# A change to a kernel

A Trainium2 kernel in raw Bass. Each change is traced through the code before it is run; then its result is given, and at the end why.

## The inputs

The reference program's inputs, by name, type and shape:

~~~text
x: float32 [8, 256, 128]
ctx_1024: float32 [8, 256, 128]
mask_BxS2_bf1: bool [8, 256]
L0_xattn_w_q: float32 [128, 128]
L0_xattn_w_k: float32 [128, 128]
L0_xattn_w_v: float32 [128, 128]
L0_xattn_w_o: float32 [128, 128]
L0_ffn_w_gate: int32 [384, 128]
L0_ffn_w_up: int32 [384, 128]
L0_ffn_w_down: int32 [128, 384]
~~~

## The kernel

This version passes the check below. Parts that the changes do not touch are left out, as marked.

~~~python
from contextlib import ExitStack
import concourse.bass as bass
from concourse import mybir
F32 = mybir.dt.float32
BF16 = mybir.dt.bfloat16
I32 = mybir.dt.int32
U8 = mybir.dt.uint8
ALU = mybir.AluOpType
ACT = mybir.ActivationFunctionType
AX = mybir.AxisListType
P = 128
HEADS = 16
DK = 8
PARTS = 3
PRODUCTS = 6
Q_GROUPS = ((2, 1, 3), (1, 4, 2), (0, 1, 1))
K_GROUPS = ((0, 1, 3), (3, 2, 2), (4, 1, 1))
SPREAD = DK * PRODUCTS
MASK_ROW = SPREAD
SHIFT_ROW = MASK_ROW + 1
MAX_ROWS = MASK_ROW + 1
ROWS = SHIFT_ROW + 2
HALF_ROWS = 64
RING = 16
LANES = 4
QUADS = HEADS // LANES
VCOLS = 32
V_RING = 4
WEIGHT_SCALE = 1.0 / 127.0
EPS = 1e-5
ONES_PAIR = 1.0 + 0x3F80 / 2.0**23
def build(nc, x, ctxT, mask, wkq_in, wvo_in, wff_in, out):
    _, B, TT, D = x.shape
    S = TT * P
    HALF = HEADS // 2
    CH = 3
    LAST = B - 1
    SCALE = float(DK) ** -0.5
    with ExitStack() as ctx:
        def sb(name, shape, dt):
            return ctx.enter_context(nc.sbuf_tensor(name, shape, dt))
        def bank(name):
            return ctx.enter_context(nc.psum_tensor(name, [P, 512], F32))
        def sem(name):
            return ctx.enter_context(nc.semaphore(name))
        score_bank = [bank(f"score_bank{i}") for i in range(2)]
        max_bank = [bank(f"max_bank{i}") for i in range(2)]
        pv_bank, post_bank, ffn_bank, prep_bank = (bank(f"{n}_bank") for n in ("pv", "post", "ffn", "prep"))
        k_rows = [nc.dram_tensor(f"k_rows{b}", [SPREAD, HEADS * S], BF16, kind="Internal") for b in range(B)]
        q_rows = [nc.dram_tensor(f"q_rows{b}", [SPREAD, HEADS * S], BF16, kind="Internal") for b in range(B)]
        ident = sb("ident", [P, P], F32)
        ident_bf = sb("ident_bf", [P, P], BF16)
        minus_half = sb("minus_half", [P, B * TT], F32)
        wkq = sb("wkq", [P, 2, D], F32)
        wvo = sb("wvo", [P, 2, D], F32)
        wff_int = sb("wff_int", [P, CH * 3, P], I32)
        wff = sb("wff", [P, CH * 3, P], F32)
        mask_u8 = sb("mask_u8", [B, S], U8)
        mask_f = sb("mask_f", [B, S], F32)
        mask_bias = sb("mask_bias", [B, S], BF16)
        x_all = sb("x_all", [P, B, TT, D], F32)
        ctx_all = sb("ctx_all", [P, B, S], F32)
        x1 = sb("x1", [P, B, TT, D], F32)
        y = sb("y", [P, B, TT, D], F32)
        q_ops = [sb(f"q_ops{i}", [P, HEADS, S], BF16) for i in range(2)]
        k_ops = [sb(f"k_ops{i}", [P, HEADS, S], BF16) for i in range(2)]
        v_ops = [sb(f"v_ops{i}", [P, TT, HEADS // 2, 2, VCOLS], F32) for i in range(V_RING)]
        kq_f = sb("kq_f", [P, 2 * S], F32)
        kq_rest = sb("kq_rest", [P, 2 * S], F32)
# ... lines 70 to 75 left out
        xn1_t = sb("xn1_t", [P, S], F32)
# ... lines 77 to 82 left out
        neg_max = sb("neg_max", [P, 2, TT, HEADS], F32)
# ... lines 84 to 94 left out
        ctx_in = [sem(f"ctx_in{i}") for i in range(4)]
        wkq_loaded, wvo_loaded, wff_loaded, mask_loaded = (sem(f"{w}_loaded") for w in ("wkq", "wvo", "wff", "mask"))
        k_bounced = [sem(f"k_bounced{b}") for b in range(B)]
        q_bounced = [sem(f"q_bounced{b}") for b in range(B)]
        k_spread = [sem(f"k_spread{b}") for b in range(B)]
        q_spread = [sem(f"q_spread{b}") for b in range(B)]
        shift_spread = [[sem(f"shift_spread{b}_{g}") for g in range(2)] for b in range(B)]
        stored = sem("stored")
        ident_zero, ident_ready, consts_ready = sem("ident_zero"), sem("ident_ready"), sem("consts_ready")
        q_filled, k_filled = [sem(f"q_filled{i}") for i in range(2)], [sem(f"k_filled{i}") for i in range(2)]
        v_zero, v_filled = sem("v_zero"), sem("v_filled")
        mask_sub, mask_ready = sem("mask_sub"), sem("mask_ready")
        table_loaded, wff_ready = sem("table_loaded"), sem("wff_ready")
        k_proj, q_proj, kq_proj, v_proj = sem("k_proj"), sem("q_proj"), sem("kq_proj"), sem("v_proj")
        xn1_turned, xn2_turned = sem("xn1_turned"), sem("xn2_turned")
        scores_ready, max_scores_ready = sem("scores_ready"), sem("max_scores_ready")
# ... lines 111 to 114 left out
        k_part1, k_part2, q_part1, q_part2 = (sem(n) for n in ("k_part1", "k_part2", "q_part1", "q_part2"))
        kq_copied = sem("kq_copied")
        xn1_t_ready, xn2_t_ready, attn_t_ready = sem("xn1_t_ready"), sem("xn2_t_ready"), sem("attn_t_ready")
        v_ready, max_t_ready, tanh_ready = sem("v_ready"), sem("max_t_ready"), sem("tanh_ready")
        max_done = sem("max_done")
        stats1_done, moments1_done, var1_done = sem("stats1_done"), sem("moments1_done"), sem("var1_done")
        stats2_done, moments2_done, var2_done = sem("stats2_done"), sem("moments2_done"), sem("var2_done")
        k_rest, k0_part3, q_rest, q0_part3 = (sem(n) for n in ("k_rest", "k0_part3", "q_rest", "q0_part3"))
        recip_done, attn_done, x1_done = sem("recip_done"), sem("attn_done"), sem("x1_done")
        gated_done, hidden_done, y_done = sem("gated_done"), sem("hidden_done"), sem("y_done")
        rstd1_done, xn1_done, rstd2_done, xn2_done = (sem(n) for n in ("rstd1_done", "xn1_done", "rstd2_done",
                                                                       "xn2_done"))
        part1_done, rest_done, part2_done, part3_done = (sem(n) for n in ("part1_done", "rest_done", "part2_done",
                                                                          "part3_done"))
        k1_part3, q1_part3 = sem("k1_part3"), sem("q1_part3")
        max_part1, max_part2 = sem("max_part1"), sem("max_part2")
        block = ctx.enter_context(nc.Block())
        def rows(ops, b, n):
            first = HALF_ROWS * (b % 2)
            return ops[(b // 2) % 2][first:first + n]
        def x_wait(eng, b):
            eng.wait_ge(x_in[min(b, 2)], 16)
        def ctx_wait(eng, b):
            eng.wait_ge(ctx_in[(0, 1, 2, 2, 3, 3, 3, 3)[b]], 16)
        def from_dram(eng, b, side):
            dram, ops, wrote, landed = ((q_rows, q_ops, q_bounced, q_spread), (k_rows, k_ops, k_bounced, k_spread))[side]
            eng.wait_ge(wrote[b], 16 * PARTS)
            if b >= 4:
                eng.wait_ge(scores_ready, HEADS * (b - 3))
            eng.dma_start(rows(ops, b, SPREAD).rearrange("r h s -> r (h s)"), dram[b].ap()).then_inc(landed[b], 16)
        def spread_mask(eng, b):
            first = HALF_ROWS * (b % 2) + MASK_ROW
            eng.dma_start(k_ops[(b // 2) % 2][first:first + 1],
                          mask_bias[b:b + 1, :].rearrange("o (n s) -> o n s", n=1).broadcast_to([1, HEADS, S]))\
                .then_inc(k_spread[b], 16)
        @block.sync
        def _(sp):
            def to_dram(b, side, part):
                dram, groups, landed = ((q_rows, Q_GROUPS, q_bounced), (k_rows, K_GROUPS, k_bounced))[side]
                first, stride, n = groups[part]
                of = kq_parts[:, b % 2, part, S * (1 - side):S * (2 - side)]
                to = dram[b].ap()
                row = HEADS * S
                sp.dma_start(bass.AP(to.tensor, first * DK * row, [(S, P), (stride * DK * row, n), (1, S)]),
                             bass.AP(of.tensor, of.offset, [of.ap[0], (0, n), of.ap[1]])).then_inc(landed[b], 16)
            def spread_shift(b, g):
                first = HALF_ROWS * (b % 2) + SHIFT_ROW
                sp.wait_ge(max_t_ready, 2 * b + g + 1)
                sp.dma_start(q_ops[(b // 2) % 2][first:first + 2, HALF * g:HALF * (g + 1)], max_t[g][:, :])\
                    .then_inc(shift_spread[b][g], 16)
            def store(b):
                sp.wait_ge(y_done, b + 1)
                sp.dma_start(out[:, b], y[:, b]).then_inc(stored, 16)
            sp.dma_start(ctx_all[:, 0], ctxT[:, 0]).then_inc(ctx_in[0], 16)
            sp.dma_start(x_all[:, 0], x[:, 0]).then_inc(x_in[0], 16)
            sp.dma_start(x_all[:, 1], x[:, 1]).then_inc(x_in[1], 16)
            sp.dma_start(ctx_all[:, 1], ctxT[:, 1]).then_inc(ctx_in[1], 16)
            sp.dma_start(x_all[:, 2:B], x[:, 2:B]).then_inc(x_in[2], 16)
            for part, done in enumerate((k_part1, k_part2, k0_part3)):
                sp.wait_ge(done, 1)
                to_dram(0, 1, part)
            for part, done in enumerate((q_part1, q_part2, q0_part3)):
                sp.wait_ge(done, 1)
                to_dram(0, 0, part)
            sp.wait_ge(q_filled[0], 1)
            from_dram(sp, 0, 0)
            sp.dma_start(ctx_all[:, 2:4], ctxT[:, 2:4]).then_inc(ctx_in[2], 16)
            for part, done in enumerate((k_part1, k_part2, k1_part3)):
                sp.wait_ge(done, 1 if part == 2 else 2)
                to_dram(1, 1, part)
            for part, done in enumerate((q_part1, q_part2, q1_part3)):
                sp.wait_ge(done, 1 if part == 2 else 2)
                to_dram(1, 0, part)
            sp.wait_ge(k_filled[0], 1)
            from_dram(sp, 1, 1)
            spread_mask(sp, 1)
            from_dram(sp, 1, 0)
            sp.dma_start(wff_int[:, :, :], wff_in).then_inc(wff_loaded, 16)
            spread_shift(0, 0)
            sp.dma_start(ctx_all[:, 4:B], ctxT[:, 4:B]).then_inc(ctx_in[3], 16)
            for b in range(B):
                spread_shift(b, 1)
                if b + 2 < B:
                    for side in (1, 0):
                        for part, done in enumerate((part1_done, part2_done, part3_done)):
# ... lines 200 to 203 left out
                if b + 2 < B:
                    if b == 0:
                        sp.wait_ge(k_filled[1], 1)
                        sp.wait_ge(q_filled[1], 1)
                    from_dram(sp, b + 2, 1)
                    spread_mask(sp, b + 2)
# ... lines 210 to 214 left out
            sp.wait_ge(stored, 16 * B)
        @block.tensor
        def _(pe):
            def scores(b, k, t):
                n = HEADS * b + k
                if t == 0:
                    if k % HALF == 0:
                        pe.wait_ge(shift_spread[b][k // HALF], 16)
                    if n >= 2:
                        pe.wait_ge(probs_ready, n - 1)
                mm = pe.matmul(score_bank[k % 2][:, t * S:(t + 1) * S], rows(k_ops, b, ROWS)[:, k, t * P:(t + 1) * P],
                               rows(q_ops, b, ROWS)[:, k, :], start=True, stop=True)
                if t == TT - 1:
                    mm.then_inc(scores_ready, 1)
            def max_scores(b, k, t):
                n = HEADS * b + k
                if t == 0:
                    if k == 0:
                        pe.wait_ge(k_spread[b], 32)
                        pe.wait_ge(q_spread[b], 16)
                    if n >= 2:
                        pe.wait_ge(max_done, n - 1)
                mm = pe.matmul(max_bank[k % 2][:, t * S:(t + 1) * S],
                               rows(q_ops, b, MAX_ROWS)[:, k, t * P:(t + 1) * P],
                               rows(k_ops, b, MAX_ROWS)[:, k, :], start=True, stop=True)
                if t == TT - 1:
                    mm.then_inc(max_scores_ready, 1)
            def turn_xn1(b, to):
                pe.wait_ge(xn1_done, b + 1)
                for t in range(TT):
                    mm = pe.transpose(to[:, t * P:(t + 1) * P], xn1[:, t], ident[:, :])
                mm.then_inc(xn1_turned, 1)
            def project_k(b, to):
                ctx_wait(pe, b)
                return pe.matmul(to, wkq[:, 0], ctx_all[:, b], start=True, stop=True)
            def project_q(b, to):
                pe.wait_ge(xn1_t_ready, b + 1)
                return pe.matmul(to, wkq[:, 1], xn1_t[:, :], start=True, stop=True)
            def project_v(b, to):
                for t in range(TT):
                    mm = pe.matmul(to[:, t * P:(t + 1) * P], ctx_all[:, b, t * P:(t + 1) * P], wvo[:, 0],
                                   start=True, stop=True)
                mm.then_inc(v_proj, 1)
            def turn_max(b, g, to):
                pe.wait_ge(max_part2, 2 * b + g + 1)
                turned = to[:, :].bitcast(BF16)
                for t in range(TT):
                    mm = pe.transpose(turned[0:2 * HALF, t * P:(t + 1) * P],
                                      max_parts[:, g, t].rearrange("p i h -> p (i h)"), ident_bf[:, :])
                mm.then_inc(max_turned, 1)
            def times_v(b, quad):
                pe.wait_ge(probs_ready, HEADS * b + LANES * (quad + 1))
# ... lines 267 to 290 left out
            def turn_attn(b):
                pe.wait_ge(attn_done, b + 1)
                for t in range(TT):
                    mm = pe.transpose(post_bank[:, t * P:(t + 1) * P],
                                      attn[:, t].rearrange("p g l s d -> p (g l s d)"), ident[:, :])
                mm.then_inc(attn_turned, 1)
# ... lines 297 to 302 left out
            def turn_xn2(b):
                pe.wait_ge(xn2_done, b + 1)
                for t in range(TT):
                    mm = pe.transpose(post_bank[:, t * P:(t + 1) * P], xn2[:, t], ident[:, :])
                mm.then_inc(xn2_turned, 1)
            def project_gate(b, c, to):
                pe.wait_ge(xn2_t_ready, b + 1)
                pe.matmul(to[:, 0:S], wff[:, 2 * c], xn2_t[:, :], start=True, stop=True)
            def project_up(b, c, to):
                pe.matmul(to[:, S:2 * S], wff[:, 2 * c + 1], xn2_t[:, :], start=True, stop=True).then_inc(gate_up, 1)
            def project_gate_up(b, c, to):
                project_gate(b, c, to)
                project_up(b, c, to)
            def project_down(b, t, to):
                pe.wait_ge(hidden_done, CH * (b + 1))
                for c in range(CH):
                    mm = pe.matmul(to[:, t * P:(t + 1) * P], hidden[:, c, t * P:(t + 1) * P], wff[:, 2 * CH + c],
                                   start=c == 0, stop=c == CH - 1)
                if t == TT - 1:
                    mm.then_inc(down_done, 1)
            def both(b, k):
                for n in (k, k + 1):
                    for t in range(TT):
                        scores(b, n, t)
                        if b < LAST:
                            max_scores(b + 1, n, t)
            def keep_warm(n, to):
                for _ in range(n):
                    pe.matmul(to[:, 0:P], ident_bf[:, :], ident_bf[:, :], start=True, stop=True)
            def max_head(b, k):
                for t in range(TT):
                    max_scores(b, k, t)
            pe.wait_ge(ident_ready, 2)
            keep_warm(18, pv_bank)
            pe.wait_ge(wkq_loaded, 16)
            project_k(0, score_bank[0][:, 0:S]).then_inc(k_proj, 1)
            project_k(1, max_bank[0][:, 0:S]).then_inc(k_proj, 1)
            keep_warm(16, pv_bank)
            turn_xn1(0, score_bank[1])
            keep_warm(6, pv_bank)
            project_q(0, ffn_bank[:, 0:S]).then_inc(q_proj, 1)
            pe.wait_ge(wvo_loaded, 16)
            project_v(0, post_bank)
            turn_xn1(1, prep_bank)
            keep_warm(6, pv_bank)
            project_q(1, score_bank[1][:, 0:S]).then_inc(q_proj, 1)
            pe.wait_ge(v_ready, 1)
            project_v(1, post_bank)
            keep_warm(40, pv_bank)
            pe.wait_ge(k_rest, 2)
            for k in range(HEADS):
                max_head(0, k)
                keep_warm(4, pv_bank)
                if k == 8:
                    turn_xn1(2, prep_bank)
                if k == 10:
                    pe.wait_ge(v_ready, 2)
                    turn_max(0, 0, post_bank)
                if k == 12:
                    pe.wait_ge(xn1_t_ready, 3)
                    project_k(2, prep_bank[:, 0:S])
                    project_q(2, prep_bank[:, S:2 * S]).then_inc(kq_proj, 1)
            pe.wait_ge(q_rest, 2)
            for b in range(LAST):
                prep = b + 3 < B
                both(b, 0)
                if b >= 2:
                    turn_xn2(b - 2)
                if b == 0:
                    pe.wait_ge(kq_copied, 1)
                elif b + 2 < B:
                    pe.wait_ge(v_ready, b + 3)
                else:
                    pe.wait_ge(max_t_ready, 2 * b + 1)
                turn_max(b, 1, prep_bank)
                if b >= 1:
                    times_v(b - 1, 3)
# ... lines 380 to 390 left out
                if b == 0:
                    pe.wait_ge(v_ready, 3)
                    turn_xn1(3, prep_bank)
                if b >= 1:
# ... lines 395 to 482 left out
        def _(act):
            def exp(b, k):
                n = HEADS * b + k
                if k % LANES == 0 and n >= RING:
                    act.wait_ge(pv_done, n // LANES - RING // LANES + 1)
                act.wait_ge(scores_ready, n + 1)
                act.activation(probs[:, k % RING].rearrange("p t s -> p (t s)"), score_bank[k % 2][:, :], ACT.Exp,
                               scale=SCALE).then_inc(probs_ready, 1)
            def copy_max_t(b, g, of):
                act.wait_ge(max_turned, 2 * b + g + 1)
                if b:
                    act.wait_ge(shift_spread[b - 1][g], 16)
                act.activation(max_t[g][:, :], of[:, :].bitcast(BF16)[0:2 * HALF, 0:S], ACT.Copy)\
                    .then_inc(max_t_ready, 1)
# ... lines 497 to 502 left out
            def copy_attn_t(b):
                act.wait_ge(attn_turned, b + 1)
                if b:
                    act.wait_ge(attn_proj, b)
                act.activation(attn_t[:, :], post_bank[:, 0:S], ACT.Copy).then_inc(attn_t_ready, 1)
            def copy_xn1_t(b, of):
                act.wait_ge(xn1_turned, b + 1)
                if b:
                    if b <= 2:
                        act.wait_ge(q_proj, b)
                    else:
                        act.wait_ge(kq_proj, b - 2)
                act.activation(xn1_t[:, :], of[:, 0:S], ACT.Copy).then_inc(xn1_t_ready, 1)
            def copy_xn2_t(b):
                act.wait_ge(xn2_turned, b + 1)
                if b:
                    act.wait_ge(gate_up, CH * b)
                act.activation(xn2_t[:, :], post_bank[:, 0:S], ACT.Copy).then_inc(xn2_t_ready, 1)
            def copy_kq(b):
                act.wait_ge(kq_proj, b - 1)
                if b > 2:
                    act.wait_ge(rest_done, b - 2)
                act.activation(kq_f[:, :], prep_bank[:, :], ACT.Copy).then_inc(kq_copied, 1)
            def part1(b, part, proj, of, lo, done):
                act.wait_ge(proj, b + 1)
                act.activation(kq_parts[:, b, part, lo:lo + S], of, ACT.Copy).then_inc(done, 1)
            def place_v(b, of):
                act.wait_ge(v_proj, b + 1)
                if b < V_RING:
                    act.wait_ge(v_filled, b + 1)
                else:
                    act.wait_ge(pv_done, QUADS * (b - V_RING + 1))
                to = v_ops[b % V_RING][:, :, :, :, :]
                act.activation(bass.AP(to.tensor, to.offset, [to.ap[0], (2 * VCOLS, TT * HEADS // 2), (VCOLS + DK, 2),
                                                              (1, DK)]),
                               of[:, 0:TT * D].rearrange("p (n s d) -> p n s d", s=2, d=DK), ACT.Copy)\
                    .then_inc(v_ready, 1)
            def gate_tanh(b, c, of):
                n = CH * b + c
                act.wait_ge(gate_up, n + 1)
                if n >= 2:
                    act.wait_ge(gated_done, n - 1)
                act.activation(tanh[:, n % 2], of[:, 0:S], ACT.Tanh, scale=0.5 * WEIGHT_SCALE).then_inc(tanh_ready, 1)
            act.dma_start(wkq[:, :, :], wkq_in).then_inc(wkq_loaded, 16)
            act.dma_start(wvo[:, :, :], wvo_in).then_inc(wvo_loaded, 16)
            act.dma_start(mask_u8[:, :], mask).then_inc(mask_loaded, 16)
            act.wait_ge(ident_ready, 1)
            act.activation(tanh[:, 0, 0:1], ident[:, 0:1], ACT.Exp).then_inc(table_loaded, 1)
            act.activation(k_ops[1][:, :, :].rearrange("p h s -> p (h s)").bitcast(F32),
                           ident[:, 0:1].broadcast_to([P, HEADS * S // 2]), ACT.Copy, bias=ONES_PAIR, scale=0.0)\
                .then_inc(k_filled[1], 1)
            part1(0, 0, k_proj, score_bank[0][:, 0:S], 0, k_part1)
            part1(0, 1, k_rest, kq_rest[:, 0:S], 0, k_part2)
            part1(1, 0, k_proj, max_bank[0][:, 0:S], 0, k_part1)
            copy_xn1_t(0, score_bank[1])
            part1(0, 0, q_proj, ffn_bank[:, 0:S], S, q_part1)
            part1(1, 1, k_rest, kq_f[:, 0:S], 0, k_part2)
            part1(0, 1, q_rest, kq_rest[:, S:2 * S], S, q_part2)
            act.wait_ge(mask_ready, 1)
            act.wait_ge(k_filled[0], 1)
            spread_mask(act, 0)
            from_dram(act, 0, 1)
            place_v(0, post_bank)
            copy_xn1_t(1, prep_bank)
            part1(1, 0, q_proj, score_bank[1][:, 0:S], S, q_part1)
            part1(1, 1, q_rest, kq_f[:, S:2 * S], S, q_part2)
            place_v(1, post_bank)
            copy_xn1_t(2, prep_bank)
            copy_max_t(0, 0, post_bank)
            copy_kq(2)
            act.wait_ge(wff_loaded, 16)
            act.activation(wff[:, :, :], wff_int[:, :, :], ACT.Copy).then_inc(wff_ready, 1)
            for b in range(LAST):
                exp(b, 0)
                exp(b, 1)
                if b >= 2:
# ... lines 579 to 589 left out
                    copy_xn1_t(b + 3, prep_bank)
                if b >= 2:
                    gate_tanh(b - 2, 0, ffn_bank)
                exp(b, 6)
                exp(b, 7)
                if b + 3 < B:
                    copy_kq(b + 3)
                if b >= 1:
                    copy_attn_t(b - 1)
                exp(b, 8)
                exp(b, 9)
                copy_max_t(b + 1, 0, prep_bank)
                exp(b, 10)
# ... lines 603 to 643 left out
            gate_tanh(b, 1, score_bank[1])
            gate_tanh(b, 2, max_bank[1])
        @block.vector
        def _(dve):
            def head_max(b, k):
                dve.wait_ge(max_scores_ready, HEADS * b + k + 1)
                dve.tensor_reduce(neg_max[:, b % 2, :, k], max_bank[k % 2][:, :].rearrange("p (t s) -> p t s", t=TT),
                                  AX.X, ALU.max, negate=True).then_inc(max_done, 1)
            def parts_of_max(b, g):
                of = neg_max[:, b % 2, :, HALF * g:HALF * (g + 1)]
                dve.wait_ge(max_done, HEADS * b + HALF * (g + 1))
                dve.tensor_copy(max_parts[:, g, :, 0], of).then_inc(max_part1, 1)
                dve.wait_ge(max_part1, 2 * b + g + 1)
                dve.tensor_tensor(max_parts[:, g, :, 1], of, max_parts[:, g, :, 0], ALU.subtract)\
                    .then_inc(max_part2, 1)
            def stats_of_x(b):
                x_wait(dve, b)
                for t in range(TT):
                    ins = dve.bn_stats(stats1[:, b, t], x_all[:, b, t])
                ins.then_inc(stats1_done, 1)
            def moments_of_x(b):
                dve.wait_ge(stats1_done, b + 1)
                for t in range(TT):
                    ins = dve.bn_aggr(moments1[:, b, t], stats1[:, b, t])
                ins.then_inc(moments1_done, 1)
            def eps_of_x(b):
                dve.wait_ge(moments1_done, b + 1)
                dve.tensor_scalar(var1[:, TT * b:TT * (b + 1)], moments1[:, b, :, 1], EPS, None, ALU.add)\
                    .then_inc(var1_done, 1)
            def normalise_x(b):
                dve.wait_ge(rstd1_done, b + 1)
                if b:
                    dve.wait_ge(xn1_turned, b)
                for t in range(TT):
                    n = TT * b + t
                    ins = dve.tensor_scalar(xn1[:, t], x_all[:, b, t], moments1[:, b, t, 0:1], rstd1[:, n:n + 1],
                                            ALU.subtract, ALU.mult)
                ins.then_inc(xn1_done, 1)
            def rest(b, part1, of, to, lo, done):
                dve.wait_ge(part1, b + 1)
                dve.tensor_tensor(to[:, lo:lo + S], of, kq_parts[:, b, 0, lo:lo + S], ALU.subtract).then_inc(done, 1)
            def part3(part2, lo, done):
                dve.wait_ge(part2, 1)
                dve.tensor_tensor(kq_parts[:, 0, 2, lo:lo + S], kq_rest[:, lo:lo + S], kq_parts[:, 0, 1, lo:lo + S],
                                  ALU.subtract).then_inc(done, 1)
            def reciprocals(b):
                dve.wait_ge(pv_turned, b + 1)
                turned = post_bank[:, :].rearrange("p (n c) -> p n c", c=VCOLS)
                dve.reciprocal(recip[:, :, :], turned[:, :, 2 * DK:2 * DK + 2]).then_inc(recip_done, 1)
# ... lines 693 to 700 left out
            def residual(b):
                dve.wait_ge(attn_proj, b + 1)
                dve.tensor_tensor(x1[:, b], post_bank[:, 0:TT * D].rearrange("p (t d) -> p t d", t=TT), x_all[:, b],
                                  ALU.add).then_inc(x1_done, 1)
            def stats_of_x1(b):
                dve.wait_ge(x1_done, b + 1)
                for t in range(TT):
                    ins = dve.bn_stats(stats2[:, t], x1[:, b, t])
                ins.then_inc(stats2_done, 1)
# ... lines 710 to 716 left out
            def eps_of_x1(b):
                dve.wait_ge(moments2_done, b + 1)
                dve.tensor_scalar(var2[:, :], moments2[:, :, 1], EPS, None, ALU.add).then_inc(var2_done, 1)
            def hide(b, c, of):
                n = CH * b + c
                dve.wait_ge(tanh_ready, n + 1)
                dve.scalar_tensor_tensor(out=gated[:, n % 2], in0=tanh[:, n % 2], scalar=1.0, in1=of[:, 0:S],
                                         op0=ALU.add, op1=ALU.mult).then_inc(gated_done, 1)
                dve.wait_ge(gated_done, n + 1)
                dve.tensor_tensor(hidden[:, c], of[:, S:2 * S], gated[:, n % 2], ALU.mult).then_inc(hidden_done, 1)
            def output(b, of):
                dve.wait_ge(down_done, b + 1)
                dve.scalar_tensor_tensor(out=y[:, b], in0=of[:, 0:TT * D].rearrange("p (t d) -> p t d", t=TT),
                                         scalar=0.5 * WEIGHT_SCALE**3, in1=x1[:, b], op0=ALU.mult, op1=ALU.add)\
                    .then_inc(y_done, 1)
            def fill_q(i):
                dve.memset(q_ops[i][:, :, :].rearrange("p h s -> p (h s)").bitcast(F32), ONES_PAIR)\
                    .then_inc(q_filled[i], 1)
            fill_q(0)
            fill_q(1)
            stats_of_x(0)
            moments_of_x(0)
            eps_of_x(0)
            rest(0, k_part1, score_bank[0][:, 0:S], kq_rest, 0, k_rest)
            part3(k_part2, 0, k0_part3)
            normalise_x(0)
            stats_of_x(1)
            moments_of_x(1)
            eps_of_x(1)
            rest(1, k_part1, max_bank[0][:, 0:S], kq_f, 0, k_rest)
            dve.wait_ge(mask_loaded, 16)
            dve.tensor_scalar(mask_f[:, :], mask_u8[:, :], -1.0, 3e38, ALU.add, ALU.mult).then_inc(mask_sub, 1)
            normalise_x(1)
            rest(0, q_part1, ffn_bank[:, 0:S], kq_rest, S, q_rest)
            dve.wait_ge(mask_sub, 1)
            dve.tensor_scalar(mask_bias[:, :], mask_f[:, :], 1e3, None, ALU.mult).then_inc(mask_ready, 1)
            part3(q_part2, S, q0_part3)
            stats_of_x(2)
            moments_of_x(2)
            eps_of_x(2)
            rest(1, q_part1, score_bank[1][:, 0:S], kq_f, S, q_rest)
            stats_of_x(3)
            moments_of_x(3)
            eps_of_x(3)
            for k in range(HEADS):
                head_max(0, k)
                if k == HALF - 1:
                    parts_of_max(0, 0)
            parts_of_max(0, 1)
            for b in range(LAST):
                head_max(b + 1, 0)
                head_max(b + 1, 1)
                if b >= 3:
                    hide(b - 3, 2, ffn_bank)
                head_max(b + 1, 2)
# ... lines 772 to 777 left out
                    reciprocals(b - 1)
                    normalise(b - 1)
                head_max(b + 1, 6)
                head_max(b + 1, 7)
                if b >= 2:
                    hide(b - 2, 0, ffn_bank)
                if b < 2:
                    for c in range(2 * b + 4, 2 * b + 6):
                        stats_of_x(c)
                        moments_of_x(c)
                        eps_of_x(c)
                head_max(b + 1, 8)
                head_max(b + 1, 9)
                if b >= 1:
# ... lines 792 to 838 left out
        def _(pool):
            def root_of_x(b):
                pool.wait_ge(var1_done, b + 1)
                pool.tensor_tensor(rstd1[:, TT * b:TT * (b + 1)], var1[:, TT * b:TT * (b + 1)],
                                   minus_half[:, TT * b:TT * (b + 1)], ALU.pow).then_inc(rstd1_done, 1)
            def normalise_x(b):
                pool.wait_ge(rstd1_done, b + 1)
                pool.wait_ge(xn1_turned, b)
                for t in range(TT):
                    n = TT * b + t
                    ins = pool.tensor_scalar(xn1[:, t], x_all[:, b, t], moments1[:, b, t, 0:1], rstd1[:, n:n + 1],
                                             ALU.subtract, ALU.mult)
                ins.then_inc(xn1_done, 1)
            def part3_of_1(part2, lo, done):
                pool.wait_ge(part2, 2)
                pool.tensor_tensor(kq_parts[:, 1, 2, lo:lo + S], kq_f[:, lo:lo + S], kq_parts[:, 1, 1, lo:lo + S],
                                   ALU.subtract).then_inc(done, 1)
            def split_kq(b):
                pool.wait_ge(kq_copied, b - 1)
                pool.wait_ge(k_bounced[b - 2], 16 * PARTS)
                pool.wait_ge(q_bounced[b - 2], 16 * PARTS)
                pool.tensor_copy(kq_parts[:, b % 2, 0], kq_f[:, :]).then_inc(part1_done, 1)
                pool.wait_ge(part1_done, b - 1)
                pool.tensor_tensor(kq_rest[:, :], kq_f[:, :], kq_parts[:, b % 2, 0], ALU.subtract)\
                    .then_inc(rest_done, 1)
                pool.wait_ge(rest_done, b - 1)
                pool.tensor_copy(kq_parts[:, b % 2, 1], kq_rest[:, :]).then_inc(part2_done, 1)
            def part3_kq(b):
                pool.wait_ge(part2_done, b - 1)
                pool.tensor_tensor(kq_parts[:, b % 2, 2], kq_rest[:, :], kq_parts[:, b % 2, 1], ALU.subtract)\
                    .then_inc(part3_done, 1)
            def parts_of_max(b, g):
                of = neg_max[:, b % 2, :, HALF * g:HALF * (g + 1)]
                pool.wait_ge(max_done, HEADS * b + HALF * (g + 1))
                pool.tensor_copy(max_parts[:, g, :, 0], of).then_inc(max_part1, 1)
                pool.wait_ge(max_part1, 2 * b + g + 1)
                pool.tensor_tensor(max_parts[:, g, :, 1], of, max_parts[:, g, :, 0], ALU.subtract)\
                    .then_inc(max_part2, 1)
            def root_of_x1(b):
                pool.wait_ge(var2_done, b + 1)
                pool.tensor_tensor(rstd2[:, :], var2[:, :], minus_half[:, 0:TT], ALU.pow).then_inc(rstd2_done, 1)
# ... lines 880 to 887 left out
            def fill_v(i):
                to = v_ops[i][:, :, :, :, :]
                pool.memset(to, 0.0).then_inc(v_zero, 1)
                pool.wait_ge(v_zero, i + 1)
                pool.memset(bass.AP(to.tensor, to.offset + 2 * DK, [to.ap[0], (2 * VCOLS, TT * HEADS // 2),
                                                                    (VCOLS + 1, 2)]), 1.0).then_inc(v_filled, 1)
            pool.memset(ident[:, :], 0.0).then_inc(ident_zero, 1)
            pool.memset(ident_bf[:, :], 0.0).then_inc(ident_zero, 1)
            pool.memset(minus_half[:, :], -0.5).then_inc(consts_ready, 1)
            pool.wait_ge(ident_zero, 2)
            for m in (ident, ident_bf):
                pool.affine_select(out=m[:, :], in_=m[:, :], compare_op=ALU.not_equal, fill=1.0, base=0,
                                   pattern=[[-1, P]], channel_multiplier=1).then_inc(ident_ready, 1)
            pool.memset(k_ops[0][:, :, :].rearrange("p h s -> p (h s)").bitcast(F32), ONES_PAIR)\
                .then_inc(k_filled[0], 1)
            pool.wait_ge(consts_ready, 1)
            root_of_x(0)
            root_of_x(1)
            part3_of_1(k_part2, 0, k1_part3)
            fill_v(0)
            part3_of_1(q_part2, S, q1_part3)
            root_of_x(2)
            normalise_x(2)
            fill_v(1)
            root_of_x(3)
            split_kq(2)
            part3_kq(2)
            fill_v(2)
            fill_v(3)
            for b in range(LAST):
                if b + 3 < B:
                    normalise_x(b + 3)
                parts_of_max(b + 1, 0)
                if b + 3 < B:
                    split_kq(b + 3)
# ... lines 923 to 932 left out
INPUTS = ("x", "ctxT", "mask", "w_kq", "w_vo", "w_ff")
def kernel(x, ctx_1024, mask_BxS2_bf1, L0_xattn_w_q, L0_xattn_w_k, L0_xattn_w_v, L0_xattn_w_o, L0_ffn_w_gate,
# ... lines 935 to 938 left out
    def by_place(w):
        w = np.asarray(w)
        return w.reshape(HEADS, DK, w.shape[1]).transpose(2, 1, 0).reshape(w.shape[1], HEADS * DK)
    def by_lane(w):
        w = np.asarray(w)
        return w.reshape(-1, 2, 2, LANES, DK).transpose(0, 1, 3, 2, 4).reshape(w.shape)
# ... lines 945 to 960 left out
    aps = [nc.dram_tensor(name, arrays[name].shape, mybir.dt.from_np(arrays[name].dtype), kind="ExternalInput").ap()
           for name in INPUTS]
    out = nc.dram_tensor("out", by_row.shape, F32, kind="ExternalOutput").ap()
# ... lines 964 to 967 left out
~~~

## The check

Each version is built for the chip and then run in the instruction-level simulator with its race detector on. The run must end, and the outputs must be finite and agree with the reference within bounds. A version can fail by a data race, a semaphore race, a deadlock, NaN or inf, wrong values, a read of memory that it has not written, or a refusal by the build. The simulator fills memory that was never written with NaN and refuses most reads of bytes that still belong to an earlier tile.

## Change 1, to the kernel above

~~~diff
--- before.py
+++ after.py
@@ -29,6 +29,8 @@
 WEIGHT_SCALE = 1.0 / 127.0
 EPS = 1e-5
 ONES_PAIR = 1.0 + 0x3F80 / 2.0**23
+GROUP = 32
+OF_GROUP = GROUP // DK
 def build(nc, x, ctxT, mask, wkq_in, wvo_in, wff_in, out):
     _, B, TT, D = x.shape
     S = TT * P
@@ -58,6 +60,13 @@
         mask_u8 = sb("mask_u8", [B, S], U8)
         mask_f = sb("mask_f", [B, S], F32)
         mask_bias = sb("mask_bias", [B, S], BF16)
+        head_rows = sb("head_rows", [P, OF_GROUP], F32)
+        k_heads = sb("k_heads", [P, OF_GROUP, S], F32)
+        q_heads = sb("q_heads", [P, S], F32)
+        ones_row = sb("ones_row", [P, P], BF16)
+        mask0_u8 = sb("mask0_u8", [P, S], U8)
+        mask0_f = sb("mask0_f", [P, S], F32)
+        mask0 = sb("mask0", [P, S], BF16)
         x_all = sb("x_all", [P, B, TT, D], F32)
         ctx_all = sb("ctx_all", [P, B, S], F32)
         x1 = sb("x1", [P, B, TT, D], F32)
@@ -98,6 +107,10 @@
         q_bounced = [sem(f"q_bounced{b}") for b in range(B)]
         k_spread = [sem(f"k_spread{b}") for b in range(B)]
         q_spread = [sem(f"q_spread{b}") for b in range(B)]
+        mask0_loaded = sem("mask0_loaded")
+        head_rows_ready, k_heads_ready, q_heads_ready = sem("head_rows_ready"), sem("k_heads_ready"), sem("q_heads_ready")
+        q_heads_proj = sem("q_heads_proj")
+        ones_ready, mask0_sub, mask0_ready = sem("ones_ready"), sem("mask0_sub"), sem("mask0_ready")
         shift_spread = [[sem(f"shift_spread{b}_{g}") for g in range(2)] for b in range(B)]
         stored = sem("stored")
         ident_zero, ident_ready, consts_ready = sem("ident_zero"), sem("ident_ready"), sem("consts_ready")
@@ -128,6 +141,7 @@
                                                                           "part3_done"))
         k1_part3, q1_part3 = sem("k1_part3"), sem("q1_part3")
         max_part1, max_part2 = sem("max_part1"), sem("max_part2")
+        first_max_bank = max_bank + score_bank
         block = ctx.enter_context(nc.Block())
         def rows(ops, b, n):
             first = HALF_ROWS * (b % 2)
@@ -165,7 +179,6 @@
             def store(b):
                 sp.wait_ge(y_done, b + 1)
                 sp.dma_start(out[:, b], y[:, b]).then_inc(stored, 16)
-            sp.dma_start(ctx_all[:, 0], ctxT[:, 0]).then_inc(ctx_in[0], 16)
             sp.dma_start(x_all[:, 0], x[:, 0]).then_inc(x_in[0], 16)
             sp.dma_start(x_all[:, 1], x[:, 1]).then_inc(x_in[1], 16)
             sp.dma_start(ctx_all[:, 1], ctxT[:, 1]).then_inc(ctx_in[1], 16)
@@ -176,12 +189,11 @@
             for part, done in enumerate((q_part1, q_part2, q0_part3)):
                 sp.wait_ge(done, 1)
                 to_dram(0, 0, part)
-            sp.wait_ge(q_filled[0], 1)
-            from_dram(sp, 0, 0)
-            sp.dma_start(ctx_all[:, 2:4], ctxT[:, 2:4]).then_inc(ctx_in[2], 16)
             for part, done in enumerate((k_part1, k_part2, k1_part3)):
                 sp.wait_ge(done, 1 if part == 2 else 2)
                 to_dram(1, 1, part)
+            sp.wait_ge(q_filled[0], 1)
+            from_dram(sp, 0, 0)
             for part, done in enumerate((q_part1, q_part2, q1_part3)):
                 sp.wait_ge(done, 1 if part == 2 else 2)
                 to_dram(1, 0, part)
@@ -189,8 +201,9 @@
             from_dram(sp, 1, 1)
             spread_mask(sp, 1)
             from_dram(sp, 1, 0)
+            spread_shift(0, 0)
+            sp.dma_start(ctx_all[:, 2:4], ctxT[:, 2:4]).then_inc(ctx_in[2], 16)
             sp.dma_start(wff_int[:, :, :], wff_in).then_inc(wff_loaded, 16)
-            spread_shift(0, 0)
             sp.dma_start(ctx_all[:, 4:B], ctxT[:, 4:B]).then_inc(ctx_in[3], 16)
             for b in range(B):
                 spread_shift(b, 1)
@@ -218,6 +231,10 @@
             def scores(b, k, t):
                 n = HEADS * b + k
                 if t == 0:
+                    if n == 0:
+                        pe.wait_ge(k_spread[0], 32)
+                        pe.wait_ge(q_spread[0], 16)
+                        pe.wait_ge(max_done, HEADS)
                     if k % HALF == 0:
                         pe.wait_ge(shift_spread[b][k // HALF], 16)
                     if n >= 2:
@@ -232,8 +249,7 @@
                     if k == 0:
                         pe.wait_ge(k_spread[b], 32)
                         pe.wait_ge(q_spread[b], 16)
-                    if n >= 2:
-                        pe.wait_ge(max_done, n - 1)
+                    pe.wait_ge(max_done, n - 1)
                 mm = pe.matmul(max_bank[k % 2][:, t * S:(t + 1) * S],
                                rows(q_ops, b, MAX_ROWS)[:, k, t * P:(t + 1) * P],
                                rows(k_ops, b, MAX_ROWS)[:, k, :], start=True, stop=True)
@@ -329,40 +345,68 @@
             def keep_warm(n, to):
                 for _ in range(n):
                     pe.matmul(to[:, 0:P], ident_bf[:, :], ident_bf[:, :], start=True, stop=True)
-            def max_head(b, k):
-                for t in range(TT):
-                    max_scores(b, k, t)
+            def first_max_scores(k):
+                if k == 0:
+                    pe.wait_ge(q_heads_ready, 1)
+                    pe.wait_ge(ones_ready, 1)
+                    pe.wait_ge(mask0_ready, 1)
+                if k % 4 == 0:
+                    pe.wait_ge(k_heads_ready, k // 4 + 1)
+                if k >= 4:
+                    pe.wait_ge(max_done, k - 3)
+                r = GROUP * (k % 4)
+                to = first_max_bank[k % 4]
+                for t in range(TT):
+                    pe.matmul(to[:, t * S:(t + 1) * S], q_heads[r:r + GROUP, t * P:(t + 1) * P],
+                              k_heads[r:r + GROUP, k // 4], start=True, stop=False)
+                    mm = pe.matmul(to[:, t * S:(t + 1) * S], ones_row[r:r + 1, :], mask0[r:r + 1, :],
+                                   start=False, stop=True)
+                mm.then_inc(max_scores_ready, 1)
+            def project_for_heads(side, to, of):
+                return pe.matmul(to, wkq[:, side].rearrange("p (d j g) -> p g j d", d=DK, j=OF_GROUP), of,
+                                 start=True, stop=True)
             pe.wait_ge(ident_ready, 2)
-            keep_warm(18, pv_bank)
+            keep_warm(18, max_bank[0])
             pe.wait_ge(wkq_loaded, 16)
-            project_k(0, score_bank[0][:, 0:S]).then_inc(k_proj, 1)
-            project_k(1, max_bank[0][:, 0:S]).then_inc(k_proj, 1)
-            keep_warm(16, pv_bank)
-            turn_xn1(0, score_bank[1])
-            keep_warm(6, pv_bank)
+            project_for_heads(0, pv_bank[:, S:2 * S], ctx_all[:, 0])
+            project_k(0, pv_bank[:, 0:S]).then_inc(k_proj, 1)
+            project_k(1, prep_bank[:, 0:S]).then_inc(k_proj, 1)
+            keep_warm(8, max_bank[0])
+            turn_xn1(0, score_bank[0])
+            keep_warm(6, max_bank[0])
+            pe.wait_ge(xn1_t_ready, 1)
+            project_for_heads(1, post_bank[:, 0:S], xn1_t[:, :]).then_inc(q_heads_proj, 1)
             project_q(0, ffn_bank[:, 0:S]).then_inc(q_proj, 1)
+            keep_warm(4, max_bank[0])
+            first_max_scores(0)
+            turn_xn1(1, post_bank)
+            first_max_scores(1)
+            first_max_scores(2)
+            project_q(1, post_bank[:, 0:S]).then_inc(q_proj, 1)
+            first_max_scores(3)
+            first_max_scores(4)
+            first_max_scores(5)
             pe.wait_ge(wvo_loaded, 16)
-            project_v(0, post_bank)
-            turn_xn1(1, prep_bank)
-            keep_warm(6, pv_bank)
-            project_q(1, score_bank[1][:, 0:S]).then_inc(q_proj, 1)
-            pe.wait_ge(v_ready, 1)
-            project_v(1, post_bank)
-            keep_warm(40, pv_bank)
+            pe.wait_ge(q_rest, 1)
+            project_v(0, ffn_bank)
+            first_max_scores(6)
+            first_max_scores(7)
             pe.wait_ge(k_rest, 2)
-            for k in range(HEADS):
-                max_head(0, k)
-                keep_warm(4, pv_bank)
-                if k == 8:
-                    turn_xn1(2, prep_bank)
-                if k == 10:
-                    pe.wait_ge(v_ready, 2)
-                    turn_max(0, 0, post_bank)
-                if k == 12:
-                    pe.wait_ge(xn1_t_ready, 3)
-                    project_k(2, prep_bank[:, 0:S])
-                    project_q(2, prep_bank[:, S:2 * S]).then_inc(kq_proj, 1)
+            project_v(1, prep_bank)
+            first_max_scores(8)
+            turn_xn1(2, pv_bank)
+            first_max_scores(9)
+            first_max_scores(10)
             pe.wait_ge(q_rest, 2)
+            turn_max(0, 0, post_bank)
+            first_max_scores(11)
+            first_max_scores(12)
+            pe.wait_ge(xn1_t_ready, 3)
+            project_k(2, pv_bank[:, 0:S])
+            project_q(2, pv_bank[:, S:2 * S]).then_inc(kq_proj, 1)
+            first_max_scores(13)
+            first_max_scores(14)
+            first_max_scores(15)
             for b in range(LAST):
                 prep = b + 3 < B
                 both(b, 0)
@@ -370,6 +414,7 @@
                     turn_xn2(b - 2)
                 if b == 0:
                     pe.wait_ge(kq_copied, 1)
+                    pe.wait_ge(v_ready, 2)
                 elif b + 2 < B:
                     pe.wait_ge(v_ready, b + 3)
                 else:
@@ -518,11 +563,11 @@
                 if b:
                     act.wait_ge(gate_up, CH * b)
                 act.activation(xn2_t[:, :], post_bank[:, 0:S], ACT.Copy).then_inc(xn2_t_ready, 1)
-            def copy_kq(b):
+            def copy_kq(b, of):
                 act.wait_ge(kq_proj, b - 1)
                 if b > 2:
                     act.wait_ge(rest_done, b - 2)
-                act.activation(kq_f[:, :], prep_bank[:, :], ACT.Copy).then_inc(kq_copied, 1)
+                act.activation(kq_f[:, :], of[:, :], ACT.Copy).then_inc(kq_copied, 1)
             def part1(b, part, proj, of, lo, done):
                 act.wait_ge(proj, b + 1)
                 act.activation(kq_parts[:, b, part, lo:lo + S], of, ACT.Copy).then_inc(done, 1)
@@ -543,33 +588,45 @@
                 if n >= 2:
                     act.wait_ge(gated_done, n - 1)
                 act.activation(tanh[:, n % 2], of[:, 0:S], ACT.Tanh, scale=0.5 * WEIGHT_SCALE).then_inc(tanh_ready, 1)
+            def k_of_heads(j):
+                if j == 0:
+                    act.wait_ge(head_rows_ready, 1)
+                act.activation(k_heads[:, j], pv_bank[:, S:2 * S], ACT.Copy, scale=head_rows[:, j:j + 1])\
+                    .then_inc(k_heads_ready, 1)
             act.dma_start(wkq[:, :, :], wkq_in).then_inc(wkq_loaded, 16)
+            act.dma_start(ctx_all[:, 0], ctxT[:, 0]).then_inc(ctx_in[0], 16)
+            act.dma_start(mask0_u8[:, :], mask[0:1, :].broadcast_to([P, S])).then_inc(mask0_loaded, 16)
+            act.dma_start(mask_u8[:, :], mask).then_inc(mask_loaded, 16)
             act.dma_start(wvo[:, :, :], wvo_in).then_inc(wvo_loaded, 16)
-            act.dma_start(mask_u8[:, :], mask).then_inc(mask_loaded, 16)
             act.wait_ge(ident_ready, 1)
             act.activation(tanh[:, 0, 0:1], ident[:, 0:1], ACT.Exp).then_inc(table_loaded, 1)
-            act.activation(k_ops[1][:, :, :].rearrange("p h s -> p (h s)").bitcast(F32),
-                           ident[:, 0:1].broadcast_to([P, HEADS * S // 2]), ACT.Copy, bias=ONES_PAIR, scale=0.0)\
-                .then_inc(k_filled[1], 1)
-            part1(0, 0, k_proj, score_bank[0][:, 0:S], 0, k_part1)
+            part1(0, 0, k_proj, pv_bank[:, 0:S], 0, k_part1)
+            k_of_heads(0)
             part1(0, 1, k_rest, kq_rest[:, 0:S], 0, k_part2)
-            part1(1, 0, k_proj, max_bank[0][:, 0:S], 0, k_part1)
-            copy_xn1_t(0, score_bank[1])
+            for j in range(1, OF_GROUP):
+                k_of_heads(j)
+            part1(1, 0, k_proj, prep_bank[:, 0:S], 0, k_part1)
+            copy_xn1_t(0, score_bank[0])
+            act.wait_ge(q_heads_proj, 1)
+            act.activation(q_heads[:, :], post_bank[:, 0:S], ACT.Copy).then_inc(q_heads_ready, 1)
             part1(0, 0, q_proj, ffn_bank[:, 0:S], S, q_part1)
             part1(1, 1, k_rest, kq_f[:, 0:S], 0, k_part2)
+            copy_xn1_t(1, post_bank)
             part1(0, 1, q_rest, kq_rest[:, S:2 * S], S, q_part2)
+            part1(1, 0, q_proj, post_bank[:, 0:S], S, q_part1)
             act.wait_ge(mask_ready, 1)
             act.wait_ge(k_filled[0], 1)
             spread_mask(act, 0)
             from_dram(act, 0, 1)
-            place_v(0, post_bank)
-            copy_xn1_t(1, prep_bank)
-            part1(1, 0, q_proj, score_bank[1][:, 0:S], S, q_part1)
             part1(1, 1, q_rest, kq_f[:, S:2 * S], S, q_part2)
-            place_v(1, post_bank)
-            copy_xn1_t(2, prep_bank)
+            place_v(0, ffn_bank)
+            place_v(1, prep_bank)
+            copy_xn1_t(2, pv_bank)
             copy_max_t(0, 0, post_bank)
-            copy_kq(2)
+            copy_kq(2, pv_bank)
+            act.activation(k_ops[1][:, :, :].rearrange("p h s -> p (h s)").bitcast(F32),
+                           ident[:, 0:1].broadcast_to([P, HEADS * S // 2]), ACT.Copy, bias=ONES_PAIR, scale=0.0)\
+                .then_inc(k_filled[1], 1)
             act.wait_ge(wff_loaded, 16)
             act.activation(wff[:, :, :], wff_int[:, :, :], ACT.Copy).then_inc(wff_ready, 1)
             for b in range(LAST):
@@ -593,7 +650,7 @@
                 exp(b, 6)
                 exp(b, 7)
                 if b + 3 < B:
-                    copy_kq(b + 3)
+                    copy_kq(b + 3, prep_bank)
                 if b >= 1:
                     copy_attn_t(b - 1)
                 exp(b, 8)
@@ -647,7 +704,8 @@
         def _(dve):
             def head_max(b, k):
                 dve.wait_ge(max_scores_ready, HEADS * b + k + 1)
-                dve.tensor_reduce(neg_max[:, b % 2, :, k], max_bank[k % 2][:, :].rearrange("p (t s) -> p t s", t=TT),
+                bank = max_bank[k % 2] if b else first_max_bank[k % 4]
+                dve.tensor_reduce(neg_max[:, b % 2, :, k], bank[:, :].rearrange("p (t s) -> p t s", t=TT),
                                   AX.X, ALU.max, negate=True).then_inc(max_done, 1)
             def parts_of_max(b, g):
                 of = neg_max[:, b % 2, :, HALF * g:HALF * (g + 1)]
@@ -733,33 +791,39 @@
                 dve.memset(q_ops[i][:, :, :].rearrange("p h s -> p (h s)").bitcast(F32), ONES_PAIR)\
                     .then_inc(q_filled[i], 1)
             fill_q(0)
-            fill_q(1)
+            dve.wait_ge(ident_ready, 1)
+            dve.tensor_reduce(head_rows[:, :], ident[:, :].rearrange("p (g j d) -> p j g d", j=OF_GROUP, d=DK), AX.XY,
+                              ALU.max).then_inc(head_rows_ready, 1)
             stats_of_x(0)
             moments_of_x(0)
             eps_of_x(0)
-            rest(0, k_part1, score_bank[0][:, 0:S], kq_rest, 0, k_rest)
+            rest(0, k_part1, pv_bank[:, 0:S], kq_rest, 0, k_rest)
+            dve.wait_ge(mask0_loaded, 16)
+            dve.tensor_scalar(mask0_f[:, :], mask0_u8[:, :], -1.0, 3e38, ALU.add, ALU.mult).then_inc(mask0_sub, 1)
             part3(k_part2, 0, k0_part3)
             normalise_x(0)
             stats_of_x(1)
             moments_of_x(1)
             eps_of_x(1)
-            rest(1, k_part1, max_bank[0][:, 0:S], kq_f, 0, k_rest)
+            rest(1, k_part1, prep_bank[:, 0:S], kq_f, 0, k_rest)
+            dve.wait_ge(mask0_sub, 1)
+            dve.tensor_scalar(mask0[:, :], mask0_f[:, :], 1e3, None, ALU.mult).then_inc(mask0_ready, 1)
             dve.wait_ge(mask_loaded, 16)
             dve.tensor_scalar(mask_f[:, :], mask_u8[:, :], -1.0, 3e38, ALU.add, ALU.mult).then_inc(mask_sub, 1)
             normalise_x(1)
             rest(0, q_part1, ffn_bank[:, 0:S], kq_rest, S, q_rest)
+            part3(q_part2, S, q0_part3)
             dve.wait_ge(mask_sub, 1)
             dve.tensor_scalar(mask_bias[:, :], mask_f[:, :], 1e3, None, ALU.mult).then_inc(mask_ready, 1)
-            part3(q_part2, S, q0_part3)
-            stats_of_x(2)
-            moments_of_x(2)
-            eps_of_x(2)
-            rest(1, q_part1, score_bank[1][:, 0:S], kq_f, S, q_rest)
-            stats_of_x(3)
-            moments_of_x(3)
-            eps_of_x(3)
             for k in range(HEADS):
                 head_max(0, k)
+                if k == 1:
+                    rest(1, q_part1, post_bank[:, 0:S], kq_f, S, q_rest)
+                if k == 3:
+                    stats_of_x(2)
+                if k == 4:
+                    moments_of_x(2)
+                    eps_of_x(2)
                 if k == HALF - 1:
                     parts_of_max(0, 0)
             parts_of_max(0, 1)
@@ -781,8 +845,12 @@
                 head_max(b + 1, 7)
                 if b >= 2:
                     hide(b - 2, 0, ffn_bank)
-                if b < 2:
-                    for c in range(2 * b + 4, 2 * b + 6):
+                if b == 0:
+                    stats_of_x(3)
+                    moments_of_x(3)
+                    eps_of_x(3)
+                if b in (1, 2):
+                    for c in range(2 * b + 2, 2 * b + 4):
                         stats_of_x(c)
                         moments_of_x(c)
                         eps_of_x(c)
@@ -898,6 +966,7 @@
             for m in (ident, ident_bf):
                 pool.affine_select(out=m[:, :], in_=m[:, :], compare_op=ALU.not_equal, fill=1.0, base=0,
                                    pattern=[[-1, P]], channel_multiplier=1).then_inc(ident_ready, 1)
+            pool.memset(ones_row[:, :], 1.0).then_inc(ones_ready, 1)
             pool.memset(k_ops[0][:, :, :].rearrange("p h s -> p (h s)").bitcast(F32), ONES_PAIR)\
                 .then_inc(k_filled[0], 1)
             pool.wait_ge(consts_ready, 1)
@@ -909,10 +978,12 @@
             root_of_x(2)
             normalise_x(2)
             fill_v(1)
-            root_of_x(3)
+            pool.memset(q_ops[1][:, :, :].rearrange("p h s -> p (h s)").bitcast(F32), ONES_PAIR)\
+                .then_inc(q_filled[1], 1)
             split_kq(2)
             part3_kq(2)
             fill_v(2)
+            root_of_x(3)
             fill_v(3)
             for b in range(LAST):
                 if b + 3 < B:
~~~

### Trace

1. Diff, in order.
 - Constants GROUP=32 and OF_GROUP=4.
 - SBUF tiles head_rows, k_heads, q_heads, ones_row and mask0_u8/f/mask0, with their semaphores. first_max_bank = max_bank + score_bank (4 banks).
 - SP: ctx_all[0] moves to ACT; from_dram(0,0) goes after K of batch 1; ctx_all[2:4] goes behind spread_shift(0,0).
 - PE: scores gains waits at n==0; max_scores waits max_done unconditionally; first_max_scores replaces max_head; start-up banks are reassigned; v_ready 2 is added at b==0.
 - ACT: k_of_heads, the q_heads copy, copy_kq(b, of), and the k_ops[1] fill later.
 - DVE: head_rows, mask0 and new banks; stats of x(2) inside the first head loop; x(3) at b==0 after head_max(b+1,7); x(4),x(5) at b==1; x(6),x(7) at b==2.
 - Pool: ones_row, the q_ops[1] fill, and root_of_x(3) after fill_v(2).

2. Does the head layout agree? by_place gives column d*16+h. The view "p (d j g) -> p g j d" has h=4j+g and output row 32g+8j+d. head_rows[p,j] is 1 where p//8%4==j. For k=6, r=64 and j=1, so h=6. For k=15, r=96 and j=3, so h=15. Correct.

3. Are the new matmuls legal? K=32 operands start at 0/32/64/96, and the K=1 mask pair starts at the same r. Each bank k%4 belongs to one row tile, so two row tiles never share a bank during these heads. The first matmul has start=True and the mask follows with start=False in the same columns; t=0 is closed before t=1 clears bits. Values: 1 times -inf or 0, as the mask row already gave.

4. First writers. q_heads is guarded by q_heads_ready, ones_row by ones_ready, mask0 by mask0_ready and k_heads by k_heads_ready k//4+1. mask0_u8 is read after mask0_loaded 16. spread_mask(sp,1) has no direct mask wait, but SP first waits q_part2>=2, which ACT raises after its wait on mask_ready. Closed.

5. PSUM reuse.
 - post_bank: q_heads_ready precedes turn_xn1(1), xn1_t_ready 2 precedes project_q(1), q_rest 2 precedes turn_max(0,0).
 - ffn_bank: q_rest 1 precedes project_v(0). prep_bank: k_rest 2 precedes project_v(1), and v_ready 2 precedes turn_max(0,1).
 - pv_bank at turn_xn1(2): head 8 waits k_heads_ready only to 3, yet k_of_heads(3) also reads it. q_heads_ready comes from a later ACT instruction, and the Trainium skill describes the ScalarE queue as strict FIFO. Closed.
 - scores(0,0) waits max_done 16, covering heads 14 and 15 in score_bank.
 - max_scores n=16 waits 15; head 12 was the last reader of max_bank[0].

6. One pair remains open in pv_bank. After k_part1=1, DVE `rest(0, k_part1, pv_bank[:, 0:S], ...)` reads the bank while ACT goes on to k_of_heads(0), reading `pv_bank[:, S:2 * S]`. Only k_of_heads 1..3 follow the k_rest wait. The Trainium skill's PSUM page counts ScalarE-read with VectorE-read in one bank and quadrant as a collision, even on disjoint columns. Whether the simulator flags two reads is not stated, so this is a possible B.

7. Does the start-up progress? DVE at k==1 waits q_part1 2; ACT waits q_proj 2; PE project_q(1) follows head 2, which needs no max_done. Head 4 waits max_done 1 and head 8 waits 5. x(2) moments and eps follow head_max(0,4), so turn_xn1(2), after head 8, is reachable. spread_shift(0,0) needs turn_max(0,0), which does not need ctx_all[2:4]. project_k(2) follows. Closed.

8. Now x(3). Previously its statistics were ready before the first head loop. In the new code DVE runs head_max(1,0)..head_max(1,7), then `if b == 0:` stats, moments and eps of x(3), which raises var1_done to 4. Pool root_of_x(3) waits 4; normalise_x(3) waits rstd1_done 4; PE `turn_xn1(3, prep_bank)` waits xn1_done 4. head_max(1,7) waits max_scores_ready 24, raised by the second half of both(0,6).

9. Where does turn_xn1(3) stand relative to both(0,6)? PE lines between times_v and it are partly left out. The printed neighbours bear on it. ACT issues copy_xn1_t(b+3) before exp(b,6), and copy_kq(b+3) after exp(b,7). The printed pairing is turn_xn2 after both(b,0) with ACT work after exp(b,1). The same spacing puts turn_xn1(3) after both(0,4), before both(0,6). The wait `pe.wait_ge(v_ready, 3)` beside it fits that early place too. ACT's order alone would still allow a place right after both(0,6), since scores(0,7) needs only probs_ready 6, so the printed lines do not prove it.

10. If it is before both(0,6), the cycle is: PE turn_xn1(3) waits xn1_done 4; Pool waits var1_done 4; DVE waits max_scores_ready 23 for head_max(1,6); PE issues that only in both(0,6), behind turn_xn1(3). No schedule escapes, since each queue is in order.

11. The next batch has the same pressure. Pool normalise_x(4) opens b=1, so root_of_x(4) must sit earlier in Pool's program, in the b=0 trip (left out). It waits var1_done 5, which moved from DVE b=0 to DVE b=1 after head_max(2,7). Any Pool work of b=0 behind that root waits too. parts_of_max(1,1) is not printed in the loop; whichever engine runs it, PE turn_max(1,1) needs it straight after both(1,0). A Pool copy behind the root would close a second cycle.

12. SBUF reuse: kq_f is overwritten by copy_kq(2) only after kq_proj 1, which follows xn1_done 3, behind Pool's part3_of_1. xn1_t is rewritten after q_proj. Both close.

13. Weighing: layout, masks and bank hand-offs hold. Two places remain: the unordered ACT/DVE reads of pv_bank, which count only if reads are checked, and the delayed statistics of x(3) and x(4), which feed PE and Pool work placed ahead of the matmuls DVE needs first. The second is the likelier stop, though its exact position rests on partly omitted lines. The forecast is a deadlock.

Verdict before the run: it deadlocks (chance of passing: 36 in 100).

### Result

The version was refused by the build.

~~~text
AssertionError: matmul: the stationary operand (lhsT) lowers to [[256, 128], [1, 4], [4, 4], [16, 8]], which must be a [K, M] pattern with exactly one free dimension (got 4 dims including the partition dim); slice or rearrange lhsT so its free dims merge (the compiler back end: "RHS AP can only have one free dimension")
  line 1035, in kernel: build(nc, *aps, out)
  line 229, in build: @block.tensor
  line 371, in _: project_for_heads(0, pv_bank[:, S:2 * S], ctx_all[:, 0])
  line 366, in project_for_heads: return pe.matmul(to, wkq[:, side].rearrange("p (d j g) -> p g j d", d=DK, j=OF_GROUP), of,
~~~

## Trying a fix

The message rejects the stationary operand of `project_for_heads(0, pv_bank[:, S:2 * S], ctx_all[:, 0])`: its free dimensions are [1, 4], [4, 4] and [16, 8], and only one is allowed. The change's view "p (d j g) -> p g j d" makes them from column 16d+4j+g. For fixed g that column is 4(4d+j)+g, one step of 4 over 32 columns. A repair can use one matmul per group, writing 32 output partitions, with row 32g+4d+j. `head_rows` must then mark p%4 == j. This keeps the groups and adds no weight tile; both sides use the helper, so q and k rows still match. The same call also reads `ctx_all[:, 0]` before `project_k` executes `ctx_wait(pe, 0)`; the wkq wait does not order that load, so the wait must precede it.

~~~diff
--- before.py
+++ after.py
@@ -364,9 +364,12 @@
                 mm.then_inc(max_scores_ready, 1)
             def project_for_heads(side, to, of):
-                return pe.matmul(to, wkq[:, side].rearrange("p (d j g) -> p g j d", d=DK, j=OF_GROUP), of,
-                                 start=True, stop=True)
+                weights = wkq[:, side].rearrange("p (n g) -> p g n", g=P // GROUP)
+                for g in range(P // GROUP):
+                    mm = pe.matmul(to[GROUP * g:GROUP * (g + 1), :], weights[:, g], of, start=True, stop=True)
+                return mm
             pe.wait_ge(ident_ready, 2)
             keep_warm(18, max_bank[0])
             pe.wait_ge(wkq_loaded, 16)
+            ctx_wait(pe, 0)
             project_for_heads(0, pv_bank[:, S:2 * S], ctx_all[:, 0])
             project_k(0, pv_bank[:, 0:S]).then_inc(k_proj, 1)
@@ -793,5 +796,5 @@
             fill_q(0)
             dve.wait_ge(ident_ready, 1)
-            dve.tensor_reduce(head_rows[:, :], ident[:, :].rearrange("p (g j d) -> p j g d", j=OF_GROUP, d=DK), AX.XY,
+            dve.tensor_reduce(head_rows[:, :], ident[:, :].rearrange("p (n j) -> p j n", j=OF_GROUP), AX.X,
                               ALU.max).then_inc(head_rows_ready, 1)
             stats_of_x(0)
~~~

Each stationary operand now has one free dimension, and its four outputs start at partitions 0, 32, 64 and 96. The increment stays on the last matmul, so no count changes. The mask p%4 == j selects the eight rows of head 4j+g. The load is waited for before its first read. The hidden risk is the one of steps 8 to 11: x(3) and x(4) statistics behind head maxima that likely left-out PE order holds back. That makes a deadlock likelier than a pass. Chance of passing: 30 in 100.

The patched version failed with a data race.

~~~text
PsumBankConflict: PSUM bank conflict (core 0): DVE READ(pv_bank) and the earlier Activation READ(pv_bank) both use PSUM bank 4, partitions 0-31, and nothing orders them: the earlier instruction is Activation instruction #8 and engine DVE is only synchronized with Activation instructions through #7. Two engines may not access one 2048-byte PSUM bank within the same 32-partition quadrant at the same time, reads included and whether or not their bytes overlap (here partitions 0-127 on Activation and 0-127 on DVE): the bank is one single-ported RAM per partition and the hardware does not arbitrate. On trn2 the NEFF runs to completion and NRT reports TRAINIUM_NC_ERROR_TYPE_PSUM_COLLISION (NRT_EXEC_COMPLETED_WITH_ERR, code 1004), a colliding read can return corrupted data and a colliding Activation or DVE write is mostly dropped; measured for every pairing of a PE write, an Activation read or write and a DVE read or write in one block, clean across quadrants and across banks. Order the two with a semaphore wait, or put them on different banks. (neuron-cc's scheduler fences such pairs, in a
~~~

### A second try, on top of the first

The run shows the refusal gone and a second fault that it hid, the one step 6 left open. The message, cut at its end, names two reads of `pv_bank`, bank 4: Activation instruction #8, and a DVE read synchronized only through #7. The first `part1` raises `k_part1`; DVE `rest(0, ...)` then reads columns 0:S while `k_of_heads(0)`, placed there by the change, reads S:2*S. The repair orders them: `k_of_heads(0)` waits for `k_rest` 1, as the later heads already do through `part1(0, 1, k_rest, ...)`. Steps 8 to 11 give a further, likely stop, which rests on left-out lines: statistics of x(3) to x(7) placed behind head maxima that wait for them. These are computed ahead again, x(3) before the main loop, which adds no wait.

~~~diff
--- before.py
+++ after.py
@@ -595,4 +595,5 @@
                 if j == 0:
                     act.wait_ge(head_rows_ready, 1)
+                    act.wait_ge(k_rest, 1)
                 act.activation(k_heads[:, j], pv_bank[:, S:2 * S], ACT.Copy, scale=head_rows[:, j:j + 1])\
                     .then_inc(k_heads_ready, 1)
@@ -831,4 +832,7 @@
                     parts_of_max(0, 0)
             parts_of_max(0, 1)
+            stats_of_x(3)
+            moments_of_x(3)
+            eps_of_x(3)
             for b in range(LAST):
                 head_max(b + 1, 0)
@@ -849,10 +853,6 @@
                 if b >= 2:
                     hide(b - 2, 0, ffn_bank)
-                if b == 0:
-                    stats_of_x(3)
-                    moments_of_x(3)
-                    eps_of_x(3)
-                if b in (1, 2):
-                    for c in range(2 * b + 2, 2 * b + 4):
+                if b < 2:
+                    for c in range(2 * b + 4, 2 * b + 6):
                         stats_of_x(c)
                         moments_of_x(c)
~~~

DVE reaches `rest(0, ...)` after `head_rows` and the statistics of x(0), none of which needs a later ACT instruction, so the new wait ends and separates the reads. The other new banks pass from their readers, ACT, DVE or both, back to PE by semaphores. Earlier statistics keep the order of `var1_done` and remove the suspected cycle. Left-out lines could still hide a bank conflict or a wait that the new bank assignment leaves short, yet a pass is likelier than not. Chance of passing: 68 in 100.

The patched version passed the check.

The last run passed, and the patched version was not run on a chip. The passing run confirms that the `k_rest` wait orders the two `pv_bank` reads. The patch cures this fault and gives up the overlap of `k_of_heads(0)` with `rest(0, ...)`. The moved statistics take back a part of the change. They rest on a guess at left-out lines, and neither they nor the added `ctx_wait` was tested alone, so the need of the moved statistics is unproven. The second try also named too much: steps 8 to 11 suspect only x(3) and x(4). The change computes x(6) and x(7) at `b == 2`, while Pool's `normalise_x(b + 3)` uses them only at b = 3 and b = 4, so no printed line puts those two behind head maxima that wait for them.

## Why change 1 failed

The build's rule decides the first fault: in a plain matmul, as here, a stationary operand has exactly one free dimension once the free dims that can merge have merged. It comes from the message. Before the change `wkq[:, 0]` and `wkq[:, 1]` were each one run of columns.

The second rule is the one that step 6 takes from the Trainium skill's PSUM page, and the second run enforces it for two reads. Before the change `k_part1` and `k_rest` sufficed, because that projection lay in `score_bank[0]` and ACT read nothing more from that bank between them.

On a chip. The build refuses this version, so no program exists and nothing reaches a chip.

The trace in hindsight. The forecast rightly leaned towards failure but named the wrong kind: a deadlock, not a refusal by the build. Step 3, "Are the new matmuls legal?", visited only `first_max_scores`. Step 2 used the view `"p (d j g) -> p g j d"` to confirm the head order and never wrote out its steps and counts, so it was assumed that this view may be a stationary operand.

Step 4 also missed a read. `project_for_heads(0, ..., ctx_all[:, 0])` came after waits on `ident_ready` and `wkq_loaded` only, while the `ctx_in[0]` wait sat in the later `project_k`. The printed lines leave that read unordered; no run was made without the added `ctx_wait(pe, 0)`.

Of the trace's two suspects, step 6 was right: its pair was the fault of the second run, and it was ranked below the deadlock. The cycle of step 10 stays likely and that of step 11 possible. Both rest on lines left out, and no run tested either, since the patched version moved the statistics and added the `k_rest` wait together.

To carry over. When a change hands a rearranged view to a matmul as its stationary operand, write out the step and count of each free dim and check that they merge into one. When a new matmul is placed ahead of an older one, check that the older one's input wait still comes before the new read. When a second engine reads a PSUM bank in a 32-partition quadrant that another engine also reads, order the two readers, even where their columns differ.
